# A change to a kernel

A Trainium2 kernel in raw Bass. Each change is traced through the code before it is run; then its result is given, and at the end why.

## The inputs

From the reference program:

~~~python
kernel_name = 'mk_adaln_d1_jaxref_r4_1a3681'
~~~

The reference program's inputs, by name, type and shape:

~~~text
L0_attn_x: float32 [1, 4096, 256]
L0_attn_Wq: float32 [16, 16, 16]
L0_attn_Wp: float32 [256, 256]
L0_attn_bp: float32 [256]
L0_ffn_ln_gamma: float32 [256]
L0_ffn_ln_beta: float32 [256]
L0_ffn_fc1_q: int32 [256, 1024]
L0_ffn_fc1_scales: float32 [2, 1024]
L0_ffn_fc1_bias: float32 [1024]
L0_ffn_fc2_q: int32 [1024, 256]
L0_ffn_fc2_scales: float32 [8, 256]
L0_ffn_fc2_bias: float32 [256]
L0_c: float32 [1, 256]
L0_wmod: float32 [256, 1536]
~~~

## The kernel

This version passes the check below. Parts that the changes do not touch are left out, as marked.

~~~python
from contextlib import ExitStack
import concourse.bass as bass
from concourse import mybir
F32, F16, BF16, I32 = mybir.dt.float32, mybir.dt.float16, mybir.dt.bfloat16, mybir.dt.int32
ALU = mybir.AluOpType
ACT = mybir.ActivationFunctionType
AX = mybir.AxisListType
P = 128
BANK = 512
N, D = 4096, 256
H, E = 16, 16
F = 1024
EPS = 1e-5
TILES = N // P
HALF = N // 2
DC = D // P
FT = F // P
GT = BANK // P
G = N // BANK
E1 = E + 1
KEEP = E - 2
KAPPA_BITS = 13
KAPPA = float(1 << KAPPA_BITS)
REACH = 120.0
Q_HEADS = 4
Q_GROUPS = H // Q_HEADS
GROUPS = G * Q_GROUPS
STEPS = TILES // 2
PAIRS = STEPS * Q_HEADS
S_RING, P_RING, K_RING = 3, 18, 4
BEHIND = 2
K_STEPS = STEPS // 4
K_PAIRS = K_STEPS * Q_HEADS
FILL_K, FILL_Q, FILL_SHIFT = 16 * 8, 16 * 8, 16 * 2
ROUNDS = -(-GROUPS * PAIRS // S_RING)
FIRST = [-(-gg * PAIRS // S_RING) for gg in range(GROUPS + 1)]
TURN_ATT, PROJECT, TURN_Z2, UP, DOWN, LATE, PIECES = 0, 2, 6, 8, 24, 36, 40
PARTS = [(0, 2), (2, 4)]
LAST_STORES = [(0, 2), (2, 3), (3, 4)]
def places(gg):
    length = FIRST[gg + 1] - FIRST[gg]
    ahead = S_RING * FIRST[gg] - gg * PAIRS
    rounds = [1] + list(range(4 if ahead == 2 else 3, length, 2))
    return rounds if length == 22 else rounds[:-1]
def units(gg):
    spans, done = [], 0
    for r in range(FIRST[gg + 1] - FIRST[gg]):
        more = 0 if r < 2 else 1 if r in places(gg) else 2
        spans.append((done, done + more))
        done += more
    return spans
def plan():
    pieces, tanhs, hiddens = {}, {}, {}
    for c in range(1, G):
        free = [FIRST[c * Q_GROUPS + g] + r for g in range(Q_GROUPS) for r in places(c * Q_GROUPS + g)]
        normed = FIRST[c * Q_GROUPS] + 20
        gap = [at for at in free[TURN_Z2:] if at <= normed]
        free = free[:TURN_Z2] + [at for at in free[TURN_Z2:] if at > normed]
        if c > 1:
            gap = (gap + [normed])[:PIECES - LATE]
            assert len(gap) == PIECES - LATE
            pieces.update({at: (c - 2, LATE + i) for i, at in enumerate(gap[:PIECES - LATE])})
        more, s = LATE - len(free), 0
        for at in range(FIRST[c * Q_GROUPS], FIRST[(c + 1) * Q_GROUPS]):
            extra = at in tanhs and at not in free and more > 0
# ... lines 66 to 72 left out
PIECE_IN, TANH_IN, HIDDEN_IN = plan()
SPARE = 128
DIRECT = 2 * BANK - SPARE
LOG2E = 1.4426950408889634
LOWEST = -118.0
ROUNDER = 1.5 * 2.0 ** 23
CENTRE, OFFSET, TRIM = 0.399430805450, 12.935136697, 0.9999978775
SLOPE, RISE = 4.245251170, 6.124500483
LEAD_BITS = float((127 - 7) * 2 ** 23 + 1887232)
def weighed_in(n):
    gg, p = divmod(n, PAIRS)
    for r, (begin, end) in enumerate(units(gg)):
        if begin <= 2 * (p // Q_HEADS) < end:
            return FIRST[gg] + r
    return FIRST[gg + 1]
def is_busy(at):
    gg = max(g for g in range(GROUPS) if FIRST[g] <= at)
    c, group = divmod(gg, Q_GROUPS)
    r = at - FIRST[gg]
    norm = c > 0 and group == 0 and 12 <= r <= 20
    base = c > 0 and group == 2 and r in (14, 16, 18)
    setup = gg == 0 and 4 <= r < 8 or gg == 1 and 4 <= r < 12
    return norm, base or setup or r == 0 and gg > 0 or (group, r) == (3, 12)
def spare_pairs():
    pairs, at = [], BEHIND
    while at + 1 < ROUNDS - 1:
        norms, others = zip(is_busy(at - BEHIND), is_busy(at + 1 - BEHIND))
        late_enough = weighed_in(S_RING * at + 2) >= at + 2
        whole = at % (P_RING // S_RING) + 1 < P_RING // S_RING
        if late_enough and whole and not any(norms) and not others[1]:
            pairs.append((at, at + 1))
        at += 2 if pairs and pairs[-1][0] == at else 1
    return pairs
SPARE_PAIRS = spare_pairs()
SPARE_ROUNDS = [at for pair in SPARE_PAIRS for at in pair]
PAIR_OF = {last: (k, first) for k, (first, last) in enumerate(SPARE_PAIRS)}
MOMENTS_IN = {FIRST[Q_GROUPS * c] + r: (2 * (c - 1) + i, i) for c in range(1, G) for i, r in enumerate((13, 19))}
def pairs_to(n):
    return sum(S_RING * at + 2 <= n for at, _ in SPARE_PAIRS)
def spares_to(at):
    return sum(spare <= at for spare in SPARE_ROUNDS)
def exps_with(n):
    at, i = divmod(n, S_RING)
    return 2 * at + 1 + i // 2
class Scope:
    def __init__(self, ctx, nc, stage):
        self.nc, self.stage, self.stack = nc, stage, ctx.enter_context(ExitStack())
    def take(self, name, words):
        return self.stack.enter_context(self.nc.sbuf_tensor(f"{self.stage}_{name}", [P, words], F32))[:, :]
    def banks(self, name, n):
        return self.stack.enter_context(self.nc.psum_tensor(f"{self.stage}_{name}", [P, n, BANK], F32))[:, :, :]
    def close(self):
        self.stack.close()
def wait(eng, semaphore, value):
    if value > 0:
        eng.wait_ge(semaphore, value)
def keep_running(pe, bank, operand, times):
    for _ in range(times):
        pe.matmul(bank, operand, operand, start=True, stop=True)
def adaln_layer(nc, x, wq_t, wp_t, bp, gamma, beta, fc1_q, fc1_s, fc1_b, fc2_q, fc2_s, fc2_b,
                c_in, wmod, eye, out):
    ctx = ExitStack()
    def sb(name, shape, dt=F32):
        return ctx.enter_context(nc.sbuf_tensor(name, shape, dt))
    def sem(name):
        return ctx.enter_context(nc.semaphore(name))
    with ctx:
        parts_dram = nc.dram_tensor("parts_dram", [2, D, N], F16, kind="Internal").ap()
        shift_dram = nc.dram_tensor("shift_dram", [2, H, N], F16, kind="Internal").ap()
# ... lines 142 to 233 left out
        def load_keys(eng, part, half):
            group, quarter = divmod(part, 4)
            head, slot = (group % Q_GROUPS) * Q_HEADS, part % K_RING
            first = half * HALF + quarter * K_STEPS * P
            of_head = parts_dram[:, head * E:(head + Q_HEADS) * E, first:first + K_STEPS * P].rearrange("s (h e) n -> s e h n", e=E)
            rows = keys[64 * half:64 * half + 64, slot, :, :]
            eng.dma_start(rows[0:E], of_head[0]).then_inc(k_in[slot], 16)
            eng.dma_start(rows[E:2 * E], of_head[0]).then_inc(k_in[slot], 16)
            eng.dma_start(rows[2 * E:3 * E], of_head[1]).then_inc(k_in[slot], 16)
            eng.dma_start(rows[3 * E:3 * E + KEEP], of_head[1, 0:KEEP]).then_inc(k_in[slot], 16)
        def first_shifts(eng, half):
            for part in range(2):
                row = 64 * half + 62 + part
                eng.dma_start(asks[row:row + 1, :, :], shift_parts[0:H, part, 0, :]).then_inc(shift0_in, 16)
        def load_asks(eng, c, group):
            heads = slice(group * Q_HEADS, (group + 1) * Q_HEADS)
            of_head = parts_dram[:, heads.start * E:heads.stop * E, c * BANK:(c + 1) * BANK].rearrange("s (h e) n -> s e h n", e=E)
            for b in range(2):
                rows = asks[64 * b:64 * b + 64, heads, :]
                eng.dma_start(rows[0:E], of_head[0]).then_inc(q_in[group], 16)
                eng.dma_start(rows[E:2 * E], of_head[1]).then_inc(q_in[group], 16)
                eng.dma_start(rows[2 * E:3 * E], of_head[0]).then_inc(q_in[group], 16)
                eng.dma_start(rows[3 * E:3 * E + KEEP], of_head[1, 0:KEEP]).then_inc(q_in[group], 16)
        def load_shifts(eng, c, group):
            heads = slice(group * Q_HEADS, (group + 1) * Q_HEADS)
            for b in range(2):
                eng.dma_start(asks[64 * b + 62:64 * b + 64, heads, :],
                              shift_dram[:, heads, c * BANK:(c + 1) * BANK]).then_inc(q_in[group], 16)
        FILL_MAX = 16 * 6
        def load_fall(eng, head, slot):
            rows = bass.ds(head * E, E)
            def put(stack, first, parts, src):
                dst = stack[first * E:(first + parts) * E, bass.ds(slot, 1), :].rearrange("s a n -> s (a n)")
                eng.dma_start(dst, src).then_inc(max_stacks, 16)
            def part(s, times):
                return parts_dram[s:s + 1, rows, :].broadcast_to([times, E, N])
# ... lines 270 to 275 left out
        with nc.Block() as block:
# ... lines 277 to 289 left out
                def stored(g):
                    sp.wait_ge(parts_stored[g % 2], (g // 2 + 1) * 16 * DC)
# ... lines 292 to 321 left out
            def _(pool):
# ... lines 323 to 326 left out
                for g in range(G):
                    tiles = slice(g * GT, (g + 1) * GT)
                    pool.wait_ge(moments_done, g + 1)
                    pool.tensor_scalar(v_eps[:, tiles], moments[:, tiles, 1], 1.0, EPS, ALU.mult, ALU.add).then_inc(eps_added, 1)
                    pool.wait_ge(eps_added, g + 1)
                    pool.tensor_tensor(rstd[:, tiles], v_eps[:, tiles], minus_half, ALU.pow).then_inc(rstd_done, 1)
                    if g == 0:
                        continue
                    pool.tensor_scalar(minus_mean[:, tiles], moments[:, tiles, 0], -1.0, 0.0, ALU.mult, ALU.add).then_inc(mean_done, 1)
                    pool.wait_ge(rstd_done, g + 1)
                    pool.wait_ge(mean_done, g)
# ... lines 338 to 351 left out
                def to_features(g):
                    act.wait_ge(z_turned, g + 1)
                    wait(act, q_tok_mm, g - 1)
                    for k in range(DC):
                        last = act.activation(h_feat[:, g % 2, k, :], ps_turn[:, k, :], ACT.Identity,
                                              bias=mod_col[:, k:k + 1], scale=mod_col[:, 2 + k:3 + k])
                    last.then_inc(h_ready, 1)
# ... lines 359 to 396 left out
                def turn(g):
                    pe.wait_ge(z_ready, g) if g else pe.wait_ge(z0_ready, 1)
                    wait(pe, h_ready, g)
                    for k in range(DC):
                        for t in range(GT):
                            last = pe.transpose(ps_turn[:, k, t * P:(t + 1) * P], z_tok[:, g % 2, t, k * P:(k + 1) * P], ident[:, :])
                    last.then_inc(z_turned, 1)
                def norms(g):
                    pe.wait_ge(sq_ready, g + 1)
                    q, b = g % 4, g // 4
                    for k in range(DC):
                        last = pe.matmul(ps_norm[32 * q:32 * q + 32, b, :], by_head[:, k, :], squares[:, k, :],
                                         start=(k == 0), stop=(k == DC - 1))
                    last.then_inc(norm_mm, 1)
# ... lines 411 to 473 left out
                def stats_of(g):
                    dve.wait_ge(x_loaded[g], 16)
                    for t in range(g * GT, (g + 1) * GT):
                        last = dve.bn_stats(stats[:, t, :], x_in[:, t, :])
                    last.then_inc(stats_done, 1)
                    dve.wait_ge(stats_done, g + 1)
                    for t in range(g * GT, (g + 1) * GT):
                        last = dve.bn_aggr(moments[:, t, :], stats[:, t, :])
                    last.then_inc(moments_done, 1)
                def normalise_first():
                    dve.wait_ge(rstd_done, 1)
                    for t in range(GT):
                        last = dve.tensor_scalar(z_tok[:, 0, t, :], x_in[:, t, :],
                                                 moments[:, t, 0:1], rstd[:, t:t + 1], ALU.subtract, ALU.mult)
                    last.then_inc(z0_ready, 1)
                def split(g):
                    dve.wait_ge(part_hi, g + 1)
                    dve.scalar_tensor_tensor(out=q_parts[:, g % 2, 1, :], in0=ps_qf.rearrange("p k n -> p (k n)"), scalar=double_gain,
                                             in1=q_parts[:, g % 2, 0, :], op0=ALU.mult, op1=ALU.subtract).then_inc(part_lo, 1)
                def half_tops(b):
                    dve.wait_ge(norm_mm, 4 * b + 4)
                    dve.tensor_reduce(half_top[:, b:b + 1], ps_norm[:, b, :], AX.X, ALU.max).then_inc(top_step, 1)
# ... lines 496 to 602 left out
        def tok(name):
            return a.take(name, GT * D).rearrange("p (t d) -> p t d", t=GT)
# ... lines 605 to 611 left out
        inverse = a.take("inverse", GT * Q_HEADS).rearrange("p (t h) -> p t h", t=GT)
        st2 = a.take("st2", GT * 6).rearrange("p (t s) -> p t s", t=GT)
        mo2 = a.take("mo2", 2 * GT * 2).rearrange("p (r t s) -> p r t s", r=2, t=GT)
        rs2 = a.take("rs2", 2 * GT).rearrange("p (r t) -> p r t", r=2)
        minus_half, v_eps = a.take("minus_half", GT), a.take("v_eps", 2 * GT).rearrange("p (r t) -> p r t", r=2)
        (sums_cleared, scores_ready, copied, exps_done, steps_done, sums_copied, sums_turned, inverse_ready,
         group_done, spare_t, spare_n, spare_in, spare_step, spare_done) = (sem(n) for n in (
             "sums_cleared", "scores_ready", "copied", "exps_done", "steps_done", "sums_copied", "sums_turned",
             "inverse_ready", "group_done", "spare_t", "spare_n", "spare_in", "spare_step", "spare_done"))
        (xn_in, xb_ready, att_turned, af_ready, proj_mm, x1_ready, n_stats, n_mom, n_rstd, scaled, hid_ready,
         base_step, z2_ready, z2_turned, fi_ready, up_mm, half_ready, tanh_done, hidden_ready, down_mm, y_ready, y_stored,
         tail_turned, tail_in, tail_up, tail_hidden, tail_down, tail_base, tail_halves, tail_centred, eps2_added) = (sem(n) for n in (
             "xn_in", "xb_ready", "att_turned", "af_ready", "proj_mm", "x1_ready", "n_stats", "n_mom", "n_rstd",
             "scaled", "hid_ready", "base_step", "z2_ready", "z2_turned", "fi_ready", "up_mm", "half_ready", "tanh_done",
             "hidden_ready", "down_mm", "y_ready", "y_stored", "tail_turned", "tail_in", "tail_up", "tail_hidden", "tail_down", "tail_base", "tail_halves", "tail_centred", "eps2_added"))
        z2 = z1
        ps_scores = a.banks("scores", 2 * S_RING)
        ps_sums, ps_out = a.banks("sums", 1)[:, 0, :], a.banks("out", 1)[:, 0, :]
        projected = [ps_scores[:, 0, 0:D], ps_scores[:, 3, 0:D], ps_out[:, 0:D], ps_out[:, D:2 * D]]
        half_sums, half_att, turned_k = [ps_scores[:, 1, :], ps_scores[:, 2, :]], [ps_scores[:, 4, :], ps_scores[:, 5, :]], [ps_scores[:, 4, :], ps_sums]
        late_sum = ps_scores[:, 2, 0:D]
        summed = [ps_scores[:, 5, 0:D], ps_scores[:, 5, D:2 * D], ps_out[:, 0:D], ps_scores[:, 3, 0:D]]
        def wide(v):
            return v.unsqueeze(1).broadcast_to([P, GT, D])
        def place(n, pairs=1):
            first = 2 * (n % P_RING)
            return probs[:, first:first + 2 * pairs, :]
        def flat(n, lo, hi):
            first = 2 * (n % P_RING)
            return probs[:, first:first + 2, :].rearrange("p s n -> p (s n)")[:, lo:hi]
        def spare_of(at):
            rounds = P_RING // S_RING
            by_round = probs.rearrange("p (a i b) n -> p a i (b n)", i=S_RING, b=2)
            return by_round[:, at % rounds:at % rounds + 2, S_RING - 1, DIRECT:2 * BANK]
        def place_free(eng, n):
            if n >= P_RING:
                eng.wait_ge(steps_done, (n - P_RING) // Q_HEADS + 1)
        def load_x(eng, o):
            eng.dma_start(x_now, x_v[:, o * GT:(o + 1) * GT, :]).then_inc(xn_in, 16)
        def store_y(eng, o, lo, hi):
            eng.dma_start(out_v[:, o * GT + lo:o * GT + hi, :], base[:, lo:hi, :]).then_inc(y_stored, 16)
        with nc.Block() as block:
            @block.sync
            def _(sp):
# ... lines 656 to 675 left out
                for part in range(4 * GROUPS):
# ... lines 677 to 684 left out
                    if within == 4 and c > 1:
                        sp.wait_ge(y_ready, 3 * (c - 2) + 3)
                        store_y(sp, c - 2, 2, GT)
                    if within == 8 and c > 0:
                        sp.wait_ge(x1_ready, 2 * c)
                        load_x(sp, c)
                    if within == 14 and c > 0:
                        sp.wait_ge(y_ready, 3 * (c - 1) + 1)
                        store_y(sp, c - 1, 0, 2)
                sp.wait_ge(y_ready, 3 * (G - 2) + 3)
                store_y(sp, G - 2, 2, GT)
                for i, (lo, hi) in enumerate(LAST_STORES):
                    sp.wait_ge(y_ready, 3 * (G - 1) + i + 1)
                    store_y(sp, G - 1, lo, hi)
                sp.wait_ge(y_stored, 16 * (2 * (G - 1) + len(LAST_STORES)))
            @block.gpsimd
            def _(pool):
                square, second, bits = (spare[:, i, :, :] for i in range(2, 5))
                def power(n, r, tiles):
                    pool.wait_ge(n_mom, n + 1)
                    pool.tensor_scalar(v_eps[:, r, tiles], mo2[:, r, tiles, 1], 1.0, EPS, ALU.mult, ALU.add).then_inc(eps2_added, 1)
                    pool.wait_ge(eps2_added, n + 1)
                    pool.tensor_tensor(rs2[:, r, tiles], v_eps[:, r, tiles], minus_half[:, tiles], ALU.pow).then_inc(n_rstd, 1)
                def exps(k, at):
                    cols = spare_of(at)
# ... lines 710 to 723 left out
                for at in range(ROUNDS):
                    for k, (first, last) in enumerate(SPARE_PAIRS):
                        if last == at + BEHIND:
                            exps(k, first)
                    if at in MOMENTS_IN:
                        power(*MOMENTS_IN[at], slice(0, GT))
                for n in range(2 * len(PARTS)):
                    part, r = divmod(n, 2)
                    power(2 * (G - 1) + n, r, slice(*PARTS[part]))
            @block.scalar
            def _(act):
                scale = ctx.enter_context(act.register("exp_scale"))
                act.reg_load(scale, exp_scale[0:1, 0:1].bitcast(I32))
                def tanh(o, f):
                    act.wait_ge(half_ready, FT * o + f + 1)
                    act.activation(hidden[:, f, :], half_in[:, f % 2, :], ACT.Tanh).then_inc(tanh_done, 1)
                for at in range(ROUNDS):
                    n = S_RING * at
                    act.wait_ge(scores_ready, n + 2)
                    place_free(act, n + 1)
                    act.activation(place(n, 2), ps_scores[:, 0:4, :], ACT.Exp, scale=scale).then_inc(exps_done, 1)
                    if at - BEHIND in TANH_IN:
                        tanh(*TANH_IN[at - BEHIND])
                    if at + 1 < ROUNDS:
                        act.wait_ge(copied, at + 1)
                        cols = flat(n + 2, 0, DIRECT if at in SPARE_ROUNDS else 2 * BANK)
                        act.activation(cols, cols, ACT.Exp, scale=scale).then_inc(exps_done, 1)
                for part, (lo, hi) in enumerate(PARTS):
                    cols, width = slice(lo * P, hi * P), (hi - lo) * P
                    for k in range(DC):
                        act.wait_ge(tail_turned, DC * part + k + 1)
                        act.activation(ffn_in[:, k, cols], turned_k[k][:, 0:width], ACT.Identity,
                                       bias=beta_col[:, k:k + 1], scale=gamma_col[:, k:k + 1]).then_inc(tail_in, 1)
                    for f in range(FT):
                        act.wait_ge(tail_up, FT * part + f + 1)
                        act.activation(hidden[:, f, cols], ps_scores[:, f % 3, 0:width], ACT.Silu, bias=b1_col[:, f:f + 1]).then_inc(tail_hidden, 1)
            @block.tensor
            def _(pe):
                pe.wait_ge(kappa_in, 16 * 8)
                pe.wait_ge(shift0_in, 16 * 4)
                def scores(n):
# ... lines 765 to 777 left out
                    for b in range(2):
                        rows, col = slice(64 * b, 64 * b + 64), (j % K_STEPS) * P
                        last = pe.matmul(ps_scores[:, 2 * i + b, :], keys[rows, part % K_RING, hq, col:col + P],
                                         asks[rows, group * Q_HEADS + hq, :], start=True, stop=True)
                    last.then_inc(scores_ready, 1)
# ... lines 783 to 796 left out
                def by_columns(to, held, moved, start, stop):
                    for q in range(4):
                        last = pe.matmul(to[32 * q:32 * q + 32, :], held[:, 32 * q:32 * q + 32], moved, start=start, stop=stop)
                    return last
                def turn(bank, source, tiles=range(GT)):
                    for t in tiles:
                        for q in range(4):
                            last = pe.matmul(bank[32 * q:32 * q + 32, t * P:(t + 1) * P],
                                             source(t)[:, 32 * q:32 * q + 32], ident[:, :], start=True, stop=True)
                    return last
                def turn_sums(gg):
                    pe.wait_ge(sums_copied, gg + 1)
                    turn(ps_sums, lambda t: sums_sb[:, t * P:(t + 1) * P]).then_inc(sums_turned, 1)
                def turn_att(o, k, bank):
                    turn(bank, lambda t: att[:, t, k * P:(k + 1) * P]).then_inc(att_turned, 1)
                def project(t, to, ks=range(DC)):
                    for k in ks:
                        last = by_columns(to, att_feat[:, k, t * P:(t + 1) * P], wp[:, k, :], k == 0, k == DC - 1)
                    if DC - 1 in ks:
                        last.then_inc(proj_mm, 1)
                def turn_z2(k, bank):
                    turn(bank, lambda t: z2[:, t, k * P:(k + 1) * P]).then_inc(z2_turned, 1)
                def up(f, k, bank):
                    last = by_columns(bank, w1[:, k, f * P:(f + 1) * P], ffn_in[:, k, :], k == 0, k == DC - 1)
                    if k == DC - 1:
                        last.then_inc(up_mm, 1)
                def down(t, f, to):
                    last = by_columns(to, hidden[:, f, t * P:(t + 1) * P], w2[:, f, :], f == 0, f == FT - 1)
                    if f == FT - 1:
                        last.then_inc(down_mm, 1)
                def out_piece(o, s):
                    if TURN_ATT <= s < TURN_ATT + DC:
                        k = s - TURN_ATT
                        if k == 0:
                            wait(pe, y_ready, 3 * o - 1)
                            pe.wait_ge(group_done, Q_GROUPS * o + 2)
                        else:
# ... lines 834 to 844 left out
                    elif TURN_Z2 <= s < TURN_Z2 + DC:
                        k = s - TURN_Z2
                        if k == 0:
                            wait(pe, y_ready, 3 * o)
                            pe.wait_ge(z2_ready, o + 1)
                        else:
# ... lines 851 to 860 left out
                    elif DOWN <= s < DOWN + GT * FT // 2:
# ... lines 862 to 866 left out
                        elif t == 2 and pair == 0:
                            pe.wait_ge(y_ready, 3 * o + 1)
                        elif s == LATE:
                            pe.wait_ge(x1_ready, 2 * (o + 1) + 2)
                        for f in (2 * pair, 2 * pair + 1):
                            down(t, f, ps_out[:, (t % 2) * D:(t % 2 + 1) * D])
                def scores_of(at):
                    for n in range(S_RING * at, min(S_RING * at + S_RING, GROUPS * PAIRS)):
                        scores(n)
                for at in range(BEHIND):
                    scores_of(at)
                for gg in range(GROUPS):
                    for r, (begin, end) in enumerate(units(gg)):
                        at = FIRST[gg] + r
                        scores_of(at + BEHIND)
                        if r == 0 and gg > 0:
                            for unit in range(units(gg - 1)[-1][1], 2 * STEPS):
                                weigh(gg - 1, unit)
                        if r == 1 and gg > 0:
                            turn_sums(gg - 1)
                        for unit in range(begin, end):
                            weigh(gg, unit)
                        if at in PIECE_IN:
                            out_piece(*PIECE_IN[at])
                o = G - 1
                pe.wait_ge(copied, ROUNDS - 1)
                pe.wait_ge(group_done, Q_GROUPS * o + 2)
                turn_att(o, 0, ps_scores[:, 4, :])
                for unit in range(units(GROUPS - 1)[-1][1], 2 * STEPS):
                    weigh(GROUPS - 1, unit)
                pe.wait_ge(af_ready, 2 * o + 1)
                pe.wait_ge(y_ready, 3 * o - 1)
                for t in range(3):
                    project(t, projected[t], [0])
                for part, (lo, hi) in enumerate(PARTS):
                    pe.wait_ge(sums_copied, GROUPS + part)
                    turn(half_sums[part], lambda t: sums_sb[:, t * P:(t + 1) * P], range(lo, hi)).then_inc(sums_turned, 1)
                for part, (lo, hi) in enumerate(PARTS):
                    pe.wait_ge(group_done, GROUPS + part)
                    turn(half_att[part], lambda t: att[:, t, P:2 * P], range(lo, hi)).then_inc(att_turned, 1)
                pe.wait_ge(af_ready, 2 * o + 2)
                for t in range(2):
                    project(t, projected[t], [1])
                pe.wait_ge(af_ready, 2 * o + 3)
                project(2, projected[2], [1])
                project(3, projected[3])
                for f in range(FT):
                    down(GT - 1, f, late_sum)
                keep_running(pe, ps_scores[:, 1, 0:P], ident[:, :], 7)
                def turn_part(part):
                    lo, hi = PARTS[part]
                    pe.wait_ge(z2_ready, o + part + 1)
                    for k in range(DC):
                        wait(pe, tail_in, DC * part - DC + k + 1 if part else 0)
                        for t in range(lo, hi):
                            col = (t - lo) * P
                            last = by_columns(turned_k[k][:, col:col + P], z2[:, t, k * P:(k + 1) * P], ident[:, :], True, True)
                        last.then_inc(tail_turned, 1)
                turn_part(0)
                for part, (lo, hi) in enumerate(PARTS):
                    cols, width = slice(lo * P, hi * P), (hi - lo) * P
                    for f in range(FT):
                        wait(pe, tail_hidden, FT * part + f - 2)
                        for k in range(DC):
                            if f == 0:
                                pe.wait_ge(tail_in, DC * part + k + 1)
                            last = by_columns(ps_scores[:, f % 3, 0:width], w1[:, k, f * P:(f + 1) * P], ffn_in[:, k, cols],
                                              k == 0, k == DC - 1)
                        last.then_inc(tail_up, 1)
                    if part + 1 < len(PARTS):
                        turn_part(part + 1)
                    for t in range(lo, hi):
                        for f in range(FT):
                            if t == lo:
                                pe.wait_ge(tail_hidden, FT * part + f + 1)
                            last = by_columns(summed[t], hidden[:, f, t * P:(t + 1) * P], w2[:, f, :],
                                              f == 0, f == FT - 1)
                        last.then_inc(tail_down, 1)
            @block.vector
            def _(dve):
                def copy_sums(gg):
                    dve.wait_ge(steps_done, STEPS * (gg + 1))
                    dve.tensor_copy(sums_sb, ps_sums).then_inc(sums_copied, 1)
                def divide(gg):
                    c, group = divmod(gg, Q_GROUPS)
                    turned = ps_sums.rearrange("p (t h e) -> p t h e", t=GT, h=Q_HEADS)
                    dve.wait_ge(sums_turned, gg + 1)
                    dve.reciprocal(inverse, turned[:, :, :, E]).then_inc(inverse_ready, 1)
                    dve.wait_ge(inverse_ready, gg + 1)
                    if c > 0 and group == 0:
                        dve.wait_ge(att_turned, 2 * c)
                    cols = slice(group * Q_HEADS * E, (group + 1) * Q_HEADS * E)
                    dve.tensor_tensor(att[:, :, cols].rearrange("p t (h e) -> p t h e", h=Q_HEADS), turned[:, :, :, 0:E],
                                      inverse.unsqueeze(3).broadcast_to([P, GT, Q_HEADS, E]), ALU.mult).then_inc(group_done, 1)
                def take_att(o, k, bank):
                    dve.wait_ge(att_turned, 2 * o + k + 1)
                    dve.tensor_copy(att_feat[:, k, :], bank).then_inc(af_ready, 1)
                def residual(o, b, bank):
                    dve.wait_ge(proj_mm, GT * o + 2 * b + 2)
                    if b == 0:
                        dve.wait_ge(xb_ready, o + 1)
                        wait(dve, base_step, 3 * o)
                    dve.tensor_tensor(x1[:, 2 * b:2 * b + 2, :], bank.rearrange("p (t d) -> p t d", d=D),
                                      x_now[:, 2 * b:2 * b + 2, :], ALU.add).then_inc(x1_ready, 1)
                def copy_scores(at):
                    if at + 1 >= ROUNDS:
                        return
                    n = S_RING * at + 2
                    bank = ps_scores[:, 4:6, :].rearrange("p s n -> p (s n)")
                    dve.wait_ge(scores_ready, n + 1)
                    place_free(dve, n)
# ... lines 978 to 983 left out
                def spare_parts(at):
                    if at in PAIR_OF:
                        k, first = PAIR_OF[at]
                        dve.wait_ge(spare_t, 2 * k + 2)
                        wait(dve, spare_step, 3 * k - 2)
                        dve.tensor_scalar(spare_whole, spare_of(first), ROUNDER, -ROUNDER, ALU.add, ALU.add).then_inc(spare_n, 1)
                        dve.wait_ge(spare_n, k + 1)
                        dve.scalar_tensor_tensor(out=spare_part, in0=spare_of(first), scalar=CENTRE, in1=spare_whole,
                                                 op0=ALU.add, op1=ALU.subtract).then_inc(spare_in, 1)
                def add_bias(o):
                    dve.wait_ge(xn_in, 16 * (o + 1))
                    dve.tensor_tensor(x_now, x_now, wide(bp_ga[:, :]), ALU.add).then_inc(xb_ready, 1)
                def base_of(o, i):
                    if i == 0:
                        wait(dve, y_stored, 32 * o)
                        if o == 0:
                            dve.wait_ge(shift_stored, 16 * 8)
                        dve.tensor_tensor(base, hid, wide(mod[:, 3, :]), ALU.mult).then_inc(base_step, 1)
                    else:
                        dve.wait_ge(base_step, 3 * o + i)
                        dve.tensor_tensor(base, base, [wide(b2_gb[:, :]), x1][i - 1], ALU.add).then_inc(base_step, 1)
                def bn_stats(src, tiles, done=False):
                    for t in tiles:
                        last = dve.bn_stats(st2[:, t, :], src[:, t, :])
                    if done:
                        last.then_inc(n_stats, 1)
                def bn_aggr(r, n):
                    dve.wait_ge(n_stats, n + 1)
                    for t in range(GT):
                        last = dve.bn_aggr(mo2[:, r, t, :], st2[:, t, :])
                    last.then_inc(n_mom, 1)
                def centre(o, half):
                    wait(dve, base_step, 3 * o)
                    dve.wait_ge(n_mom, 2 * o + 1)
                    for t in range(2 * half, 2 * half + 2):
                        last = dve.scalar_tensor_tensor(out=hid[:, t, :], in0=x1[:, t, :], scalar=mo2[:, 0, t, 0:1], in1=mod[:, 2, :],
                                                        op0=ALU.subtract, op1=ALU.mult)
                    last.then_inc(scaled, 1)
                def modulate(o, half):
                    dve.wait_ge(n_rstd, 2 * o + 1)
                    dve.wait_ge(scaled, 2 * o + half + 1)
                    for t in range(2 * half, 2 * half + 2):
                        last = dve.scalar_tensor_tensor(out=hid[:, t, :], in0=hid[:, t, :], scalar=rs2[:, 0, t:t + 1], in1=mod[:, 1, :],
                                                        op0=ALU.mult, op1=ALU.add)
                    last.then_inc(hid_ready, 1)
                def second_norm(o):
                    dve.wait_ge(n_rstd, 2 * o + 2)
                    wait(dve, z2_turned, 2 * o)
                    for t in range(GT):
                        last = dve.tensor_scalar(z2[:, t, :], hid[:, t, :], mo2[:, 1, t, 0:1], rs2[:, 1, t:t + 1], ALU.subtract, ALU.mult)
                    last.then_inc(z2_ready, 1)
# ... lines 1035 to 1057 left out
                def take_z2(o, k, bank):
                    dve.wait_ge(z2_turned, 2 * o + k + 1)
                    dve.tensor_scalar(ffn_in[:, k, :], bank, gamma_col[:, k:k + 1], beta_col[:, k:k + 1],
                                      ALU.mult, ALU.add).then_inc(fi_ready, 1)
                def take_up(o, f):
                    dve.wait_ge(up_mm, FT * o + f + 1)
                    dve.tensor_scalar(half_in[:, f % 2, :], ps_out, b1_col[:, f:f + 1], 0.5, ALU.add, ALU.mult).then_inc(half_ready, 1)
                def finish_hidden(o, f):
                    dve.wait_ge(tanh_done, FT * o + f + 1)
                    dve.scalar_tensor_tensor(out=hidden[:, f, :], in0=hidden[:, f, :], scalar=1.0, in1=half_in[:, f % 2, :],
                                             op0=ALU.add, op1=ALU.mult).then_inc(hidden_ready, 1)
                def finish_y(o, lo, hi, bank):
                    dve.wait_ge(down_mm, GT * o + hi)
                    dve.wait_ge(base_step, 3 * o + 3)
                    dve.tensor_tensor(base[:, lo:hi, :], bank.rearrange("p (t d) -> p t d", d=D),
                                      base[:, lo:hi, :], ALU.add).then_inc(y_ready, 1)
                def after_piece(o, s):
                    if TURN_ATT <= s < TURN_ATT + DC:
# ... lines 1076 to 1083 left out
                    elif s == DOWN + FT - 1:
                        finish_y(o, 0, 2, ps_out)
                    elif s in (LATE - 1, PIECES - 1):
                        t = (s - DOWN) // (FT // 2)
                        finish_y(o, t, t + 1, ps_out[:, (t % 2) * D:(t % 2 + 1) * D])
                dve.memset(ps_sums, 0.0).then_inc(sums_cleared, 1)
                gates = mod[:, 0:4:3, :]
# ... lines 1091 to 1107 left out
                def weights(part):
# ... lines 1109 to 1119 left out
                    elif part in (4, 5):
                        rows = slice((part - 4) * FT // 2, (part - 3) * FT // 2)
                        dve.scalar_tensor_tensor(out=w2[:, rows, :], in0=w2_int[:, rows, :], scalar=-128.0, in1=w2_scale[:, rows, :],
                                                 op0=ALU.add, op1=ALU.mult).then_inc(w_step, 1)
# ... lines 1124 to 1136 left out
                        if r == 1 and gg > 0:
                            divide(gg - 1)
                        if at in HIDDEN_IN:
                            finish_hidden(*HIDDEN_IN[at])
                        spare_parts(at + BEHIND)
                        if at in PIECE_IN:
                            after_piece(*PIECE_IN[at])
                        if c > 0 and group == 0:
                            norms(c - 1, r)
                        if c > 0 and group == 2 and r in (14, 16, 18):
                            base_of(c - 1, (r - 14) // 2)
                        if gg == 0 and 4 <= r < 8:
                            modulation(r - 4)
                        if gg == 1 and 4 <= r < 12:
                            weights(r - 4)
                        if (group, r) == (3, 12):
                            add_bias(c)
                o = G - 1
                take_att(o, 0, ps_scores[:, 4, :])
                dve.wait_ge(steps_done, STEPS * GROUPS)
                for lo, hi in PARTS:
                    cols = slice(lo * P, hi * P)
                    dve.tensor_copy(sums_sb[:, cols], ps_sums[:, cols]).then_inc(sums_copied, 1)
                turned = [bank.rearrange("p (t h e) -> p t h e", t=GT, h=Q_HEADS) for bank in half_sums]
                heads = slice((Q_GROUPS - 1) * Q_HEADS * E, D)
                for part, (lo, hi) in enumerate(PARTS):
                    dve.wait_ge(sums_turned, GROUPS + part)
                    dve.reciprocal(inverse[:, lo:hi, :], turned[part][:, lo:hi, :, E]).then_inc(inverse_ready, 1)
                    dve.wait_ge(inverse_ready, GROUPS + part)
                    dve.tensor_tensor(att[:, lo:hi, heads].rearrange("p t (h e) -> p t h e", h=Q_HEADS), turned[part][:, lo:hi, :, 0:E],
                                      inverse[:, lo:hi, :].unsqueeze(3).broadcast_to([P, hi - lo, Q_HEADS, E]), ALU.mult).then_inc(group_done, 1)
                for part, (lo, hi) in enumerate(PARTS):
                    cols = slice(lo * P, hi * P)
                    dve.wait_ge(att_turned, 2 * o + 2 + part)
                    dve.tensor_copy(att_feat[:, 1, cols], half_att[part][:, cols]).then_inc(af_ready, 1)
                def wide_part(v, part):
                    lo, hi = PARTS[part]
                    return v.unsqueeze(1).broadcast_to([P, hi - lo, D])
                def stats_of_part(src, part, r):
                    n = 2 * part + r
                    for t in range(*PARTS[part]):
                        last = dve.bn_stats(st2[:, t, :], src[:, t, :])
                    last.then_inc(n_stats, 1)
                    dve.wait_ge(n_stats, 2 * o + n + 1)
                    for t in range(*PARTS[part]):
                        last = dve.bn_aggr(mo2[:, r, t, :], st2[:, t, :])
                    last.then_inc(n_mom, 1)
                    dve.wait_ge(n_mom, 2 * o + n + 1)
                dve.wait_ge(z2_turned, 2 * o)
                dve.wait_ge(base_step, 3 * o)
                dve.wait_ge(xb_ready, o + 1)
                for part, (lo, hi) in enumerate(PARTS):
                    tiles = slice(lo, hi)
                    dve.wait_ge(proj_mm, GT * o + hi)
                    for t in range(lo, hi):
                        last = dve.tensor_tensor(x1[:, t, :], projected[t], x_now[:, t, :], ALU.add)
                    last.then_inc(x1_ready, 1)
                    dve.wait_ge(x1_ready, 2 * o + part + 1)
                    stats_of_part(x1, part, 0)
                    for t in range(lo, hi):
                        last = dve.scalar_tensor_tensor(out=hid[:, t, :], in0=x1[:, t, :], scalar=mo2[:, 0, t, 0:1], in1=mod[:, 2, :],
                                                        op0=ALU.subtract, op1=ALU.mult)
                    last.then_inc(tail_centred, 1)
                    dve.wait_ge(tail_centred, part + 1)
                    dve.wait_ge(n_rstd, 2 * o + 2 * part + 1)
                    for t in range(lo, hi):
                        last = dve.scalar_tensor_tensor(out=hid[:, t, :], in0=hid[:, t, :], scalar=rs2[:, 0, t:t + 1], in1=mod[:, 1, :],
                                                        op0=ALU.mult, op1=ALU.add)
                    last.then_inc(hid_ready, 1)
                    dve.wait_ge(hid_ready, 2 * o + part + 1)
                    stats_of_part(hid, part, 1)
                    if part == 0:
                        finish_y(o - 1, GT - 1, GT, late_sum)
                    dve.wait_ge(n_rstd, 2 * o + 2 * part + 2)
                    for t in range(lo, hi):
                        last = dve.tensor_scalar(z2[:, t, :], hid[:, t, :], mo2[:, 1, t, 0:1], rs2[:, 1, t:t + 1], ALU.subtract, ALU.mult)
                    last.then_inc(z2_ready, 1)
                dve.wait_ge(y_stored, 32 * o)
                for part in range(len(PARTS)):
                    tiles = slice(*PARTS[part])
                    dve.tensor_tensor(base[:, tiles, :], hid[:, tiles, :], wide_part(mod[:, 3, :], part), ALU.mult).then_inc(tail_base, 1)
                    dve.wait_ge(tail_base, 3 * part + 1)
                    dve.tensor_tensor(base[:, tiles, :], base[:, tiles, :], wide_part(b2_gb[:, :], part), ALU.add).then_inc(tail_base, 1)
                    dve.wait_ge(tail_base, 3 * part + 2)
                    dve.tensor_tensor(base[:, tiles, :], base[:, tiles, :], x1[:, tiles, :], ALU.add).then_inc(tail_base, 1)
                dve.wait_ge(tail_base, 3 * len(PARTS))
                for lo, hi in LAST_STORES:
                    dve.wait_ge(tail_down, hi)
                    for t in range(lo, hi):
                        last = dve.tensor_tensor(base[:, t, :], summed[t], base[:, t, :], ALU.add)
                    last.then_inc(y_ready, 1)
_INS = ['L0_attn_x', 'L0_attn_Wq', 'L0_attn_Wp', 'L0_attn_bp', 'L0_ffn_ln_gamma', 'L0_ffn_ln_beta', 'L0_ffn_fc1_q',
        'L0_ffn_fc1_scales', 'L0_ffn_fc1_bias', 'L0_ffn_fc2_q', 'L0_ffn_fc2_scales', 'L0_ffn_fc2_bias', 'L0_c', 'L0_wmod']
def kernel(**inputs):
    import numpy as np
    import concourse.bacc as bacc
    from concourse.bass_utils import run_bass_kernel_spmd
    arrays = {name: np.ascontiguousarray(inputs[name]) for name in _INS}
# ... lines 1235 to 1240 left out
    args = [nc.dram_tensor(name, a.shape, mybir.dt.from_np(a.dtype), kind="ExternalInput").ap() for name, a in arrays.items()]
    out = nc.dram_tensor("out", (1, N, D), F32, kind="ExternalOutput").ap()
# ... lines 1243 to 1246 left out
~~~

## The check

Each version is built for the chip and then run in the instruction-level simulator with its race detector on. The run must end, and the outputs must be finite and agree with the reference within bounds. A version can fail by a data race, a semaphore race, a deadlock, NaN or inf, wrong values, a read of memory that it has not written, or a refusal by the build. The simulator fills memory that was never written with NaN and refuses most reads of bytes that still belong to an earlier tile.

## Change 1, to the kernel above

~~~diff
--- before.py
+++ after.py
@@ -35,7 +35,8 @@
 ROUNDS = -(-GROUPS * PAIRS // S_RING)
 FIRST = [-(-gg * PAIRS // S_RING) for gg in range(GROUPS + 1)]
 TURN_ATT, PROJECT, TURN_Z2, UP, DOWN, LATE, PIECES = 0, 2, 6, 8, 24, 36, 40
-PARTS = [(0, 2), (2, 4)]
+HALVES = [(0, 2), (2, 4)]
+PARTS = [(0, 1), (1, 2), (2, 4)]
 LAST_STORES = [(0, 2), (2, 3), (3, 4)]
 def places(gg):
     length = FIRST[gg + 1] - FIRST[gg]
@@ -629,7 +630,7 @@
         ps_sums, ps_out = a.banks("sums", 1)[:, 0, :], a.banks("out", 1)[:, 0, :]
         projected = [ps_scores[:, 0, 0:D], ps_scores[:, 3, 0:D], ps_out[:, 0:D], ps_out[:, D:2 * D]]
         half_sums, half_att, turned_k = [ps_scores[:, 1, :], ps_scores[:, 2, :]], [ps_scores[:, 4, :], ps_scores[:, 5, :]], [ps_scores[:, 4, :], ps_sums]
-        late_sum = ps_scores[:, 2, 0:D]
+        late_sum = ps_scores[:, 5, D:2 * D]
         summed = [ps_scores[:, 5, 0:D], ps_scores[:, 5, D:2 * D], ps_out[:, 0:D], ps_scores[:, 3, 0:D]]
         def wide(v):
             return v.unsqueeze(1).broadcast_to([P, GT, D])
@@ -898,10 +899,10 @@
                 pe.wait_ge(y_ready, 3 * o - 1)
                 for t in range(3):
                     project(t, projected[t], [0])
-                for part, (lo, hi) in enumerate(PARTS):
+                for part, (lo, hi) in enumerate(HALVES):
                     pe.wait_ge(sums_copied, GROUPS + part)
                     turn(half_sums[part], lambda t: sums_sb[:, t * P:(t + 1) * P], range(lo, hi)).then_inc(sums_turned, 1)
-                for part, (lo, hi) in enumerate(PARTS):
+                for part, (lo, hi) in enumerate(HALVES):
                     pe.wait_ge(group_done, GROUPS + part)
                     turn(half_att[part], lambda t: att[:, t, P:2 * P], range(lo, hi)).then_inc(att_turned, 1)
                 pe.wait_ge(af_ready, 2 * o + 2)
@@ -935,6 +936,8 @@
                         last.then_inc(tail_up, 1)
                     if part + 1 < len(PARTS):
                         turn_part(part + 1)
+                    if part == 0:
+                        pe.wait_ge(y_ready, 3 * (o - 1) + 3)
                     for t in range(lo, hi):
                         for f in range(FT):
                             if t == lo:
@@ -1154,18 +1157,18 @@
                 o = G - 1
                 take_att(o, 0, ps_scores[:, 4, :])
                 dve.wait_ge(steps_done, STEPS * GROUPS)
-                for lo, hi in PARTS:
+                for lo, hi in HALVES:
                     cols = slice(lo * P, hi * P)
                     dve.tensor_copy(sums_sb[:, cols], ps_sums[:, cols]).then_inc(sums_copied, 1)
                 turned = [bank.rearrange("p (t h e) -> p t h e", t=GT, h=Q_HEADS) for bank in half_sums]
                 heads = slice((Q_GROUPS - 1) * Q_HEADS * E, D)
-                for part, (lo, hi) in enumerate(PARTS):
+                for part, (lo, hi) in enumerate(HALVES):
                     dve.wait_ge(sums_turned, GROUPS + part)
                     dve.reciprocal(inverse[:, lo:hi, :], turned[part][:, lo:hi, :, E]).then_inc(inverse_ready, 1)
                     dve.wait_ge(inverse_ready, GROUPS + part)
                     dve.tensor_tensor(att[:, lo:hi, heads].rearrange("p t (h e) -> p t h e", h=Q_HEADS), turned[part][:, lo:hi, :, 0:E],
                                       inverse[:, lo:hi, :].unsqueeze(3).broadcast_to([P, hi - lo, Q_HEADS, E]), ALU.mult).then_inc(group_done, 1)
-                for part, (lo, hi) in enumerate(PARTS):
+                for part, (lo, hi) in enumerate(HALVES):
                     cols = slice(lo * P, hi * P)
                     dve.wait_ge(att_turned, 2 * o + 2 + part)
                     dve.tensor_copy(att_feat[:, 1, cols], half_att[part][:, cols]).then_inc(af_ready, 1)
@@ -1185,8 +1188,8 @@
                 dve.wait_ge(z2_turned, 2 * o)
                 dve.wait_ge(base_step, 3 * o)
                 dve.wait_ge(xb_ready, o + 1)
-                for part, (lo, hi) in enumerate(PARTS):
-                    tiles = slice(lo, hi)
+                def centred(part):
+                    lo, hi = PARTS[part]
                     dve.wait_ge(proj_mm, GT * o + hi)
                     for t in range(lo, hi):
                         last = dve.tensor_tensor(x1[:, t, :], projected[t], x_now[:, t, :], ALU.add)
@@ -1197,6 +1200,8 @@
                         last = dve.scalar_tensor_tensor(out=hid[:, t, :], in0=x1[:, t, :], scalar=mo2[:, 0, t, 0:1], in1=mod[:, 2, :],
                                                         op0=ALU.subtract, op1=ALU.mult)
                     last.then_inc(tail_centred, 1)
+                def modulated(part):
+                    lo, hi = PARTS[part]
                     dve.wait_ge(tail_centred, part + 1)
                     dve.wait_ge(n_rstd, 2 * o + 2 * part + 1)
                     for t in range(lo, hi):
@@ -1205,12 +1210,20 @@
                     last.then_inc(hid_ready, 1)
                     dve.wait_ge(hid_ready, 2 * o + part + 1)
                     stats_of_part(hid, part, 1)
-                    if part == 0:
-                        finish_y(o - 1, GT - 1, GT, late_sum)
+                def normed(part):
+                    lo, hi = PARTS[part]
                     dve.wait_ge(n_rstd, 2 * o + 2 * part + 2)
                     for t in range(lo, hi):
                         last = dve.tensor_scalar(z2[:, t, :], hid[:, t, :], mo2[:, 1, t, 0:1], rs2[:, 1, t:t + 1], ALU.subtract, ALU.mult)
                     last.then_inc(z2_ready, 1)
+                centred(0)
+                for part in range(len(PARTS)):
+                    modulated(part)
+                    if part + 1 < len(PARTS):
+                        centred(part + 1)
+                    normed(part)
+                    if part == 0:
+                        finish_y(o - 1, GT - 1, GT, late_sum)
                 dve.wait_ge(y_stored, 32 * o)
                 for part in range(len(PARTS)):
                     tiles = slice(*PARTS[part])
~~~

### Trace

1. The hunks in order.
- Constants: `PARTS` becomes three spans, (0,1), (1,2), (2,4). The new `HALVES` holds the old two.
- `late_sum` moves from bank 2 of `ps_scores` to columns D:2D of bank 5.
- PE: the turns of sums and att loop over `HALVES`.
- PE: a wait on `y_ready` for `3 * (o - 1) + 3` is added before the part 0 down matmuls.
- DVE: the sums copy, divide and att copy loop over `HALVES`.
- DVE: the tail body is split into `centred`, `modulated`, `normed`. `centred(part + 1)` now precedes `normed(part)`, and `finish_y` of `late_sum` follows `normed(0)`.
- Unprinted code is not needed here except for counts left by earlier blocks. Here o = 7, G = 8, FT = 8, DC = 2, GT = 4.

2. `HALVES` loops. The increments of `sums_copied`, `sums_turned`, `group_done`, `att_turned` and `af_ready` still come two at a time. `half_sums[part]` and `half_att[part]` have two entries and are indexed by 0 and 1 only. PE waits `af_ready` 16 for projects 0 and 1, then 17 for tiles 2 and 3. No three-entry loop indexes these lists, so this closes.

3. Do statistics counters keep their order? DVE order is centred(0), modulated(0), centred(1), normed(0), modulated(1), centred(2), normed(1), modulated(2), normed(2). `n = 2 * part + r` gives 0, 1, 2, 3, 4, 5. The waits on `n_stats` and `n_mom` are 15 to 20, met by exactly those increments. Pool runs `for n in range(2 * len(PARTS))`, six powers with `slice(*PARTS[part])`, waiting `n_mom` 15 to 20 and `eps2_added` likewise. `modulated(part)` waits `n_rstd` 15, 17, 19 and `normed(part)` waits 16, 18, 20. The sequences agree.

4. Do the interleaved bytes collide? `centred(1)` writes x1, st2, mo2[:, 0] and hid of tile 1. Pool at that moment may read mo2[:, 1, 0] and write rs2[:, 1, 0]. `normed(0)` reads tile 0 only. The st2 tile 0 rewrite for r = 1 follows the wait on `n_mom` after `bn_aggr`. Disjoint tiles.

5. Same-engine reads after writes on DVE. The Trainium skill (VectorE: DVE Perf Modes) warns that the DRAIN does not make such a read safe. x1 is read after `x1_ready` 15, 16, 17; mo2 after `n_mom`; hid after `tail_centred` 1, 2, 3 and `hid_ready` 15, 16, 17. Earlier blocks leave two each on `x1_ready` and `hid_ready`, 14 in all. `normed` reads hid behind the `hid_ready` wait inside `modulated` of the same part. Every such read has its wait.

6. The earlier projected reads. `centred(0)` waits `proj_mm` 29 and reads bank 0, while PE may write `project(1, ...)` in bank 3. `centred(1)` waits 30 and reads bank 3 while PE writes `ps_out`. `centred(2)` waits 32, so tiles 2 and 3, which share `ps_out`, are both done. The later PE writes to bank 0 (up, f = 0) come behind `tail_in`, after `z2_ready` 8, which follows both centred(0) and centred(1). `ps_out` and bank 3 as `summed[2]` and `summed[3]` are written only in part 2, after `turn_part(2)` waits `z2_ready` 10, issued after centred(2). No bank is shared.

7. Is bank 5 free when the late down is written? Its last holder is `half_att[1]`, read by the DVE copy that raises `af_ready` to 17. PE runs `pe.wait_ge(af_ready, 2 * o + 3)` before projects 2 and 3, hence before `down(GT - 1, f, late_sum)`. The score copy before that is earlier work of DVE, so the same `af_ready` wait covers it; the last round has pairs 2046 and 2047 only, in banks 0 to 3. Free.

8. When `finish_y` reads `late_sum`, what may PE be writing? It may be in `keep_running`, bank 1; in turn_part(0), banks 4 and `ps_sums`; or in the part 0 ups, banks 0, 1, 2. The old bank 2 would have met f = 2. Bank 5 is next written by `summed[0]` in part 0, behind `pe.wait_ge(y_ready, 21)`. Earlier blocks leave `y_ready` at 20 (PE waits `3 * o - 1`), and this `finish_y` makes 21; no other increment can make it before LAST_STORES. `summed[1]`, the very columns of `late_sum`, is written later still. The read is fenced.

9. Could that wait deadlock? DVE reaches `finish_y` after normed(0), waiting `down_mm` 28, which PE's late down provides before turn_part(0), and `base_step` 21. Before its y wait, PE runs turn_part(1), needing `z2_ready` 9. DVE supplies that after `finish_y`, modulated(1), centred(2) and normed(1), whose needs are `proj_mm` 32, already issued, and Pool powers. No cycle.

10. Bank 5 now holds `summed[0]` and `summed[1]` from different parts. Does DVE read one while PE writes the other? The first store pair (0, 2) waits `tail_down` 2, after both. The `start` of `summed[1]` clears bits over the bank, as the Trainium skill (PSUM) states, but clears no data and the `summed[0]` group is complete. Values stand.

11. Turn banks over three parts. `turn_part(1)` waits `tail_in` 1, 2; `turn_part(2)` waits 3, 4. ACT raises two per part and waits `tail_turned` 1 to 6, which PE raises in that order. Each rewrite follows ACT's read of the same bank.

12. Up banks `f % 3`. Part 1, f = 0 waits `tail_hidden` 6, although f = 6 of part 0 also used bank 0 and needs 7. Between them the down loop at t == lo waits up to `tail_hidden` 8; before part 2 it waits up to 16. That closes it for both transitions.

13. hidden and ffn_in. ACT's part 0 Silu writes columns 0:P; PE's late down reads columns 3P:4P and precedes `tail_up` on PE. Part p writes its own columns; part 1 ups read ffn_in columns P:2P while nothing rewrites them. Disjoint or ordered.

14. Base and stores. SP waits `y_ready` 21 and stores tiles 2:4 of block 6. DVE waits `y_stored` 224 = 32·7 before rewriting base. Three parts give `tail_base` 9, matching `3 * len(PARTS)`. Operands such as `base[:, 0:1, :]` with `wide_part` of one tile have equal shapes.

15. Forecast: all counters and banks agree on the printed lines. The riskiest access is the DVE read of `late_sum` in bank 5 against PE's part 0 downs, closed by `pe.wait_ge(y_ready, 3 * (o - 1) + 3)`. The expected outcome is a pass.

Verdict before the run: it passes the check (chance of passing: 90 in 100).

### Result

The version passed the check. It also gave the right result on a Trainium2 chip.

## Why change 1 passed

A near version failed with a data race:

~~~text
PsumBankConflict: PSUM bank conflict (core 0): DVE READ(attend_scores) and the earlier Activation READ(attend_scores) both use PSUM bank 2, partitions 0-31, and nothing orders them: the earlier instruction is Activation instruction #1480 and engine DVE is only synchronized with Activation instructions through #1472.
Prior Instruction I-9701 : ACT Activation wait:S[tail_up]>=6 out=[dt.float32@hidden_set+2560:[[4096, 128], [1, 128]]] in=[dt.float32@attend_scores_set+1024:[[3072, 128], [1, 128]], dt.float32@b1_col_set+5:[[8, 128], [1, 1]], 1, 0] func=ActivationFunctionType.Silu  update:S[tail_hidden]++1
[cut]
~~~

From that version to this one:

~~~diff
--- before.py
+++ after.py
@@ -631,5 +631,5 @@
         projected = [ps_scores[:, 0, 0:D], ps_scores[:, 3, 0:D], ps_out[:, 0:D], ps_out[:, D:2 * D]]
         half_sums, half_att, turned_k = [ps_scores[:, 1, :], ps_scores[:, 2, :]], [ps_scores[:, 4, :], ps_scores[:, 5, :]], [ps_scores[:, 4, :], ps_sums]
-        late_sum = ps_scores[:, 2, 0:D]
+        late_sum = ps_scores[:, 5, D:2 * D]
         summed = [ps_scores[:, 5, 0:D], ps_scores[:, 5, D:2 * D], ps_out[:, 0:D], ps_scores[:, 3, 0:D]]
         def wide(v):
@@ -937,4 +937,6 @@
                     if part + 1 < len(PARTS):
                         turn_part(part + 1)
+                    if part == 0:
+                        pe.wait_ge(y_ready, 3 * (o - 1) + 3)
                     for t in range(lo, hi):
                         for f in range(FT):
@@ -1221,5 +1223,6 @@
                         centred(part + 1)
                     normed(part)
-                finish_y(o - 1, GT - 1, GT, late_sum)
+                    if part == 0:
+                        finish_y(o - 1, GT - 1, GT, late_sum)
                 dve.wait_ge(y_stored, 32 * o)
                 for part in range(len(PARTS)):
~~~

It holds because DVE's late read of `late_sum` now uses a bank that no other engine can touch at that time. `centred`/`modulated`/`normed` release `z2_ready` for part 0 before `finish_y(o - 1, GT - 1, GT, late_sum)`, so the read runs beside the part 0 ups.

The near version kept `ps_scores[:, 2, 0:D]` and called `finish_y` after the whole loop. Its message pairs that DVE read with an Activation read of bank 2 waiting `tail_up` >= 6. That is the Silu of f = 5, and 5 % 3 = 2. The rule comes from the message, and the PSUM page agrees: two engines on one bank and quadrant need an order, reads against reads included.

In the kernel before the change, `finish_y` stood before the part 0 `z2_ready` increment, so `turn_part(0)` and every up waited behind it.

This version moves the sum to `ps_scores[:, 5, D:2 * D]`, outside `f % 3` and outside `turned_k`. The next user of bank 5 is `summed[0]`. `pe.wait_ge(y_ready, 3 * (o - 1) + 3)`, value 21, holds it until `finish_y` has read. `finish_y` now comes after `normed(0)`, before `z2_ready` for part 1. Nothing that DVE waits for up to that point comes from behind the PE wait, so that wait can be met. Bank 5 without the PE wait was not run.

The trace in hindsight. The forecast was right. Step 8 decided it: bank 5 leaves the up banks, and `y_ready` 21 fences `summed[0]`. Step 9 closes the deadlock doubt, with `down_mm` 28 and `base_step` 21. Step 8 is incomplete: it asks only "what may PE be writing", while the near run failed against Activation's read of bank 2 at f = 5. Activation's tail reads use banks 0 to 2, bank 4 and `ps_sums`, so bank 5 is clear of them too. Step 7 relies in part on the left-out lines of `copy_scores`, and step 8's count of 20 in part on those of `after_piece`. The pass supports both in the simulator, and the chip run gave right values.

To carry over. When a PSUM read is moved past the semaphore increment that releases another stage, list every engine's accesses to that bank in the released stage, reads included. If the operand moves to another bank, find the wait that holds back that bank's next writer.
